# A change to a kernel

A Trainium2 kernel in raw Bass. Each change is traced through the code before it is run; then its result is given, and at the end why.

## The inputs

From the reference program:

~~~python
kernel_name = 'mk_vit_tower_d1_tok_img512_r4_83a207'
~~~

The reference program's inputs, by name, type and shape:

~~~text
x: float32 [64, 3, 112, 112]
L0_tok_W_patch: float32 [768, 128]
L0_tok_b_patch: float32 [128]
L0_tok_pos_embed: float32 [1, 49, 128]
L0_tok_W_coord: float32 [128, 8]
L0_tok_b_coord: float32 [8]
L0_tok_W_spinor: float32 [128, 4]
L0_tok_b_spinor: float32 [4]
L0_tok_W_embed: float32 [8, 128]
L0_tok_b_embed: float32 [128]
L0_tok_ln_gamma: float32 [128]
L0_tok_ln_beta: float32 [128]
L0_tok_W_out: float32 [128, 128]
L0_tok_b_out: float32 [128]
L0_attn_Lambda_re: float32 [128, 64]
L0_attn_Lambda_im: float32 [128, 64]
L0_attn_P: float32 [128, 64, 2]
L0_attn_B: float32 [128, 64, 2]
L0_attn_C: float32 [128, 64, 2]
L0_attn_D: float32 [128]
L0_attn_log_step: float32 [128]
L0_ffn_gate_w: float32 [8, 128]
L0_ffn_gate_b: float32 [8]
L0_ffn_sw1: float32 [2, 512, 128]
L0_ffn_sb1: float32 [2, 512]
L0_ffn_sw2: float32 [2, 128, 512]
L0_ffn_sb2: float32 [2, 128]
L0_ffn_rw1: float32 [8, 512, 128]
L0_ffn_rb1: float32 [8, 512]
L0_ffn_rw2: float32 [8, 128, 512]
L0_ffn_rb2: float32 [8, 128]
~~~

## The kernel

This version passes the check below. Parts that the changes do not touch are left out, as marked.

~~~python
from contextlib import ExitStack
import concourse.bass as bass
from concourse import mybir
F32 = mybir.dt.float32
F32R = mybir.dt.float32r
ALU = mybir.AluOpType
ACT = mybir.ActivationFunctionType
AX = mybir.AxisListType
B, C, IMG, P = 64, 3, 112, 16
NH = IMG // P
L = NH * NH
D = 128
DC, DS = 8, 4
N = 64
F = 512
FO = F // 128
NS, E = 2, 8
NX = NS + E
T = B * L
PAIR = 2 * L
NPAIR = B // 2
GP = 4
GT = GP * PAIR
NG = T // GT
TILES = 4
TI = B // TILES
TR = TI * NH
HR = TR // 2
KT = C * 2
HP = D // 2
CH = HP // TILES
CONV_H = 16
W_CONV = 2 * NX - D // CONV_H
W_OUT = 3
LN_EPS = 1e-5
KIND = 8
V_BPATCH, V_GAMMA, V_BETA, V_RB2 = 0, 1, 2, 3
V_SB2 = V_RB2 + E
V_B1 = V_SB2 + NS
NV = V_B1 + NX * FO
def tower(nc, x, W_patch, b_patch, pos_embed, W_coord, b_coord, W_spinor, b_spinor, W_embed, b_embed,
# ... lines 42 to 44 left out
    with ctx:
        base = (nc.sbuf_base + 31) // 32 * 32
        end = {}
        def place(name, shape, region, dt=F32):
            size = 4
            for n in shape[1:]:
                size *= n
            at = end[region]
            end[region] = (at + size + 31) // 32 * 32
            return nc.alloc_sbuf_tensor_at(name, shape, dt, offset=at)
        def region(name, start, size):
            end[name] = start
            return start + size
        def sem(name):
            return ctx.enter_context(nc.semaphore(name))
        at = base
        SA, SB_, SC, SH = 4 * F * NX * 4, PAIR * D * 4, 2 * NX * F * 4, NPAIR * D * 4
        region("w", at, SA); at = region("a", at, SA)
        region("y", at, SB_); region("cw", at + 2 * T * 4, 0); region("gt", at + 2 * T * 4 + E * GT * 4, 0); region("b1", at, 0); at = region("b", at, SB_)
        region("su", at, SC); region("cv", at, 0); region("st", at, SC); at = region("g", at, SC)
        at = region("h", at, SH)
# ... lines 66 to 69 left out
        patchT = place("patchT", [128, KT, NH, TR], "a")
        xT = [place(f"xT{i}", [D, GT], "a") for i in range(2)]
        xtok = [place(f"xtok{i}", [PAIR, GP, D], "a") for i in range(2)]
        xe = xtok
        xnT = [place(f"xnT{i}", [D, GT], "a") for i in range(2)]
        vrows = place("vrows", [NV, D], "su")
        prow = place("prow", [L, D], "su")
# ... lines 77 to 95 left out
        w1l = place("w1l", [D, NX, F], "w", F32R)
        w2h = place("w2h", [128, NX, FO, D], "w", F32R)
        w2l = place("w2l", [128, NX, FO, D], "w", F32R)
        Tt = place("Tt", [PAIR, PAIR, D], "b")
        yh = place("yh", [D, T], "y", F32R)
        yl = place("yl", [D, T], "y", F32R)
        cwb = place("cwb", [128, E, GT], "cw")
        yt = place("yt", [PAIR, GP, D], "gt")
        y32 = place("y32", [D, GT], "gt")
        lg = place("lg", [PAIR, GP, E], "gt")
        pr = place("pr", [PAIR, GP, E], "gt")
# ... lines 107 to 113 left out
        VR = place("VR", [128, HP, 2 * KIND], "b1")
        VQ = place("VQ", [128, HP, 2 * KIND], "b1")
        bT = place("bT", [128, CH, L], "b1")
        dT = place("dT", [128, CH, L], "b1")
        end["kt"] = end["b1"]
        kt = place("kt", [L, 12, D], "kt")
        RT = place("RT", [128, CH, L], "b1")
        QT = place("QT", [128, CH, L], "b1")
        Vr = place("Vr", [128, HP, KIND], "su")
        Vq = place("Vq", [128, HP, KIND], "su")
        prod = place("prod", [128, 14, HP], "su")
        par = place("par", [128, 8, HP], "b1")
        skip = place("skip", [L, D], "b1")
        assert end["b1"] <= end["b"] - SB_ // 2, (end["b1"], end["b"])
        raw1 = place("raw1", [128, NX * FO, D], "st")
        raw2 = place("raw2", [D, NX, F], "st")
        cv = [place(f"cv{i}", [128, 4 * PAIR], "cv") for i in range(2)]
        gf = [place(f"gf{i}", [128, FO, GT], "g") for i in range(2)]
        gh = [place(f"gh{i}", [128, FO, GT], "g", F32R) for i in range(2)]
        gl = [place(f"gl{i}", [128, FO, GT], "g", F32R) for i in range(2)]
        h = place("h", [PAIR, NPAIR, D], "h")
        u = place("u", [PAIR, NPAIR, D], "u")
        acc = place("acc", [D, GT], "o")
        tmp = [place(f"tmp{i}", [D, GT], "o") for i in range(2)]
        osb = place("osb", [PAIR, GP, D], "o")
        ident = place("ident", [128, 128], "k")
# ... lines 140 to 143 left out
        gwT = place("gwT", [D, E], "k")
        vcol = place("vcol", [D, NV], "k")
        posb = place("posb", [D, L], "k")
        sb2s = place("sb2s", [D, 1], "k")
# ... lines 148 to 168 left out
        kpad = nc.dram_tensor("kpad", [2 * L, D], F32).ap()
        cwd = nc.dram_tensor("cwd", [NG, GP, E, PAIR], F32).ap()
        bank = [ctx.enter_context(nc.psum_tensor(f"bank{i}", [128, 512], F32)) for i in range(8)]
# ... lines 172 to 195 left out
        gate_done, lg_ready, exp_ready, cw_ready, cw_T, cwT_ready = (sem(n) for n in ("gate_done", "lg_ready", "exp_ready", "cw_ready", "cw_T", "cwT_ready"))
        up_done, act_done, split_done, down_done = sem("up_done"), sem("act_done"), sem("split_done"), sem("down_done")
        scaled, added, out_T, out_ready = sem("scaled"), sem("added"), sem("out_T"), sem("out_ready")
        block = ctx.enter_context(nc.Block())
        def weights(i, w1, w2):
            return w1[:, i, :] if i < NX else w2[:, i - NX, :, :].rearrange("p o d -> p (o d)")
        def pairs(k, half):
            return bass.ds(2 * GP * k + GP * half, GP)
        @block.sync
        def _(sp_):
            def load_x(k, c):
                src = x[bass.ds(TI * k, TI), c].rearrange("b (p i) w -> b p (i w)", p=NH)
                sp_.dma_start(Xc[c][:, :], src).then_inc(ld_x[c], 16)
# ... lines 209 to 218 left out
            sp_.wait_ge(st_zero, 16)
            for dst, src in ((raw1[:, 0:NS * FO, :], sw1), (raw1[:, NS * FO:NX * FO, :], rw1)):
                sp_.dma_start(dst, src.rearrange("e (o p) d -> p (e o) d", p=128)).then_inc(ld_raw, 16)
            for dst, src in ((raw2[:, 0:NS, :], sw2), (raw2[:, NS:NX, :], rw2)):
                sp_.dma_start(dst, src.rearrange("e d f -> d e f")).then_inc(ld_raw, 16)
            sp_.wait_ge(st_zero, 16)
            def zero_block(b):
                dst = Tt[(1 - b) * L:(2 - b) * L, b * L:(b + 1) * L, :].rearrange("m l h -> m (l h)")
                sp_.dma_start(dst, kpad[L:2 * L, :].rearrange("l h -> (l h)").unsqueeze(0).broadcast_to([L, L * D])).then_inc(ld_toep, 16)
# ... lines 228 to 236 left out
            def routing(c, first):
                sp_.wait_ge(cwT_ready, c + 1)
                sp_.dma_start(cwd[bass.ds(c, 1)].rearrange("c g e t -> (c g e) t"), cwT[:, :]).then_inc(st_cw, 16)
                sp_.wait_ge(st_cw, 16 * (c + 1))
                for e in range(E):
                    if not first:
                        sp_.wait_ge(scaled, 9 * (c - 1) + e + 2)
                    src = cwd[bass.ds(c, 1), :, e, :].broadcast_to([128, GP, PAIR])
                    sp_.dma_start(cwb[:, e, :].rearrange("p (g t) -> p g t", g=GP), src).then_inc(ld_cw[e], 16)
            def store(c):
                sp_.wait_ge(out_ready, c + 1)
                dst = out.rearrange("b l d -> (b l) d")[bass.ds(GT * c, GT), :].rearrange("(p i) d -> i p d", p=GP)
                sp_.dma_start(dst, osb[:, :, :]).then_inc(st_out, 16)
            routing(0, True)
# ... lines 251 to 253 left out
            store(NG - 1)
            sp_.wait_ge(st_out, 16 * NG)
        @block.gpsimd
        def _(pool):
            nc.gpsimd.memset(skip[:, :], 0.0)
            nc.gpsimd.memset(zeros[:, :], 0.0).then_inc(zero_ready, 1)
            nc.gpsimd.memset(VR[:, :, :], 0.0)
            nc.gpsimd.memset(VQ[:, :, :], 0.0).then_inc(v_zeroed, 1)
            for e in range(E):
                nc.gpsimd.memset(rev[:, e:e + 1], float(E - e))
            nc.gpsimd.memset(none[:, :], 0.0)
            nc.gpsimd.memset(eps[:, :], LN_EPS)
            nc.gpsimd.memset(mhalf[:, :], -0.5).then_inc(pool_const, 1)
            pool.wait_ge(pool_const, 1)
            def inv_std(i, n):
                nc.gpsimd.tensor_tensor(rstd[i][:, 0:n], mv[i][:, 0:n, 1], eps[:, 0:n], ALU.add)
                pool.drain()
                return nc.gpsimd.tensor_tensor(rstd[i][:, 0:n], rstd[i][:, 0:n], mhalf[:, 0:n], ALU.pow)
            for k in range(TILES + 1):
                if k < TILES:
                    pool.wait_ge(rec_ready, k + 1)
                    pool.wait_ge(cauchy_done, k)
                    nc.gpsimd.tensor_tensor(QT[:, :, :], dT[:, :, :], bT[:, :, :], ALU.mult).then_inc(q_ready, 1)
                if k >= 1:
                    pool.wait_ge(stats_ready[1], k)
                    inv_std(1, 2 * GP).then_inc(rstd_ready[1], 1)
                if k < TILES:
                    pool.wait_ge(stats_ready[0], k + 1)
                    inv_std(0, 2 * GP).then_inc(rstd_ready[0], 1)
            def second_norm(c, first):
                pool.wait_ge(stats2, c + 1)
                if not first:
                    pool.wait_ge(y_ready, c)
                inv_std(0, GP)
                pool.drain()
                nc.gpsimd.tensor_tensor(shift[:, :], mv[0][:, 0:GP, 0], rstd[0][:, 0:GP], ALU.mult)
                pool.drain()
                nc.gpsimd.tensor_tensor(shift[:, :], none[:, :], shift[:, :], ALU.subtract).then_inc(rstd2, 1)
            def add_experts(c):
                for e in range(E):
                    pool.wait_ge(scaled, 9 * c + e + 2)
                    nc.gpsimd.tensor_tensor(acc[:, :], acc[:, :], tmp[e % 2][:, :], ALU.add).then_inc(added, 1)
                    pool.drain()
            second_norm(0, True)
            with pool.Fori(0, NG - 1) as c:
                second_norm(c + 1, False)
                add_experts(c)
            add_experts(NG - 1)
        @block.scalar
        def _(act):
            def load(dst, src, s):
                act.dma_start(dst, src).then_inc(s, 16)
            load(ident[:, :], c_ident, ld_par)
            load(lsraw[:, :], log_step.rearrange("(a b) -> a b", b=2), ld_par)
            for dst, src in ((praw, P_), (braw, B_), (craw, C_)):
                load(dst[:, :, :], src.rearrange("(a b) n t -> a (b n) t", b=2), ld_par)
            for dst, src in ((lre, Lambda_re), (lim, Lambda_im)):
                load(dst[:, :], src.rearrange("(a b) n -> a (b n)", b=2), ld_par)
            load(tan2[:, :], c_tan[0:1, :].broadcast_to([128, L]), ld_par)
            load(tcol[:, :], c_tan[1, :].unsqueeze(1), ld_par)
            load(dft[:, :], c_dft, ld_par)
            def rows(v):
                return v.unsqueeze(0)
            for at, src in ((V_BPATCH, rows(b_patch)), (V_GAMMA, rows(ln_gamma)), (V_BETA, rows(ln_beta)), (V_RB2, rb2),
                            (V_SB2, sb2), (V_B1, sb1.rearrange("e (o p) -> (e o) p", p=128)),
                            (V_B1 + NS * FO, rb1.rearrange("e (o p) -> (e o) p", p=128))):
                load(vrows[at:at + src.shape[0], :], src, ld_vec)
            load(prow[:, :], pos_embed[0], ld_vec)
            load(wcrow[:, :], W_coord, ld_vec)
            load(gwrow[:, :], gate_w, ld_vec)
            load(we[:, :], W_embed, ld_vec)
            load(bccol[:, :], b_coord.unsqueeze(1), ld_vec)
            load(Wp[:, :, :], W_patch.rearrange("(t p) d -> p t d", p=128), ld_tok)
            load(wsp[:, :], W_spinor, ld_tok)
            load(wout[:, :], W_out, ld_tok)
            load(brow[:, 0, :], rows(b_embed), ld_tok)
            load(brow[:, 1, :], rows(b_out), ld_tok)
            load(bsp[:, :], rows(b_spinor).broadcast_to([PAIR, DS]), ld_tok)
            load(gbb[:, :], rows(gate_b).broadcast_to([PAIR, E]), ld_tok)
            def copy_patches(k, t):
                for i, (lo, hi) in enumerate(((0, 4), (4, NH))):
                    act.wait_ge(tp_done[i], KT * k + t + 1)
                    nc.scalar.copy(patchT[:, t, lo:hi, :].rearrange("p w r -> p (w r)"),
                                   bank[i][:, 0:(hi - lo) * TR]).then_inc(tp_copied[i], 1)
            def sort_pixels(k, c):
                act.wait_ge(ld_x[c], 16 * (k + 1))
                nc.scalar.copy(Xr[c][:, :, :, :].rearrange("r w i j -> r i w j"),
                               Xc[c][:, :].rearrange("r (i w j) -> r i w j", i=P, w=NH)).then_inc(x_sorted[c], 1)
            def back(k):
                for half in range(2):
                    act.wait_ge(xnT_done[half], k + 1)
                    nc.scalar.activation(xnT[half][:, :], bank[7 - half][:, 0:GT], ACT.Identity, scale=vcol[:, V_GAMMA:V_GAMMA + 1],
                                         bias=vcol[:, V_BETA:V_BETA + 1]).then_inc(xnT_ready[half], 1)
            def back_out(k):
                for half in range(2):
                    act.wait_ge(wout_done[half], k + 1)
                    nc.scalar.copy(h[:, pairs(k, half), :].rearrange("p g d -> p (g d)"), bank[4 + half][0:PAIR, :]).then_inc(h_ready[half], 1)
            def tile(k, first, more):
                for t in range(KT):
                    copy_patches(k, t)
                    if t == 1:
                        act.wait_ge(b_ready, k + 1)
                        nc.scalar.activation(dT[:, :, :], bT[:, :, :], ACT.Square).then_inc(sq_ready, 1)
                    if t == 3 and not first:
                        back(k - 1)
                    if t == 5 and not first:
                        back_out(k - 1)
                    if t % 2 == 1 and more:
                        sort_pixels(k + 1, t // 2)
                for half in range(2):
                    act.wait_ge(a_done[half], k + 1)
                    nc.scalar.copy(xtok[half][:, :, :].rearrange("p g d -> p (g d)"), bank[6 - 4 * half][0:PAIR, :]).then_inc(xtok_ready[half], 1)
                act.wait_ge(cauchy_done, k + 1)
                nc.scalar.copy(kk[:, bass.ds(2 * CH * k, 2 * CH), :].rearrange("p c v -> p (c v)"),
                               bank[3][0:L, 0:2 * CH * KIND]).then_inc(kk_ready, 1)
            for c in range(C):
                sort_pixels(0, c)
            act.wait_ge(ls_T, 1)
            nc.scalar.activation(s2[:, :], bank[4][:, 0:HP], ACT.Exp, scale=-1.0).then_inc(s2_ready, 1)
            tile(0, True, True)
            with act.Fori(1, TILES - 1) as k:
                tile(k, False, True)
            tile(TILES - 1, False, False)
            def high_weights(lo, hi):
                for i in range(lo, hi):
                    act.wait_ge(w_T, i + 1)
                    nc.scalar.copy(weights(i, w1h, w2h), bank[i % 3][:, :]).then_inc(w_hi, 1)
            high_weights(0, W_OUT)
            act.wait_ge(k_T, 1)
            nc.scalar.copy(ksb[:, :], bank[3][0:L, 384:512]).then_inc(k_ready, 1)
            back(TILES - 1)
            back_out(TILES - 1)
            high_weights(W_OUT, NX)
            act.wait_ge(u_ready[0], TILES)
            act.wait_ge(u_ready[1], TILES)
            high_weights(NX, W_CONV)
            for i in range(D // CONV_H):
                act.wait_ge(conv_done, i + 1)
                if i >= 2:
                    act.wait_ge(conv_T, i - 1)
                nc.scalar.copy(cv[i % 2][:, :], bank[3 + 4 * (i % 2)][:, 0:4 * PAIR]).then_inc(conv_copied, 1)
                high_weights(W_CONV + i, W_CONV + i + 1)
            def norm(c, first):
                act.wait_ge(rstd2, c + 1)
                for g in range(GP):
                    last = nc.scalar.activation(yt[:, g, :], h[:, GP * c + g, :], ACT.Identity,
                                                scale=rstd[0][:, g:g + 1], bias=shift[:, g:g + 1])
                last.then_inc(y_ready, 1)
            def high_y(c, first):
                act.wait_ge(y_T, c + 1)
                if not first:
                    act.wait_ge(gate_done, c)
                    act.wait_ge(yl_ready, c)
                nc.scalar.copy(y32[:, :], bank[7][:, 0:GT])
                nc.scalar.copy(yh[:, bass.ds(GT * c, GT)], bank[7][:, 0:GT]).then_inc(yh_ready, 1)
            def exps(c):
                act.wait_ge(lg_ready, c + 1)
                nc.scalar.activation(pr[:, :, :], lg[:, :, :], ACT.Exp).then_inc(exp_ready, 1)
            def chunk(c, first, last):
                for e in range(NX):
                    if e == 4 and not last:
                        norm(c + 1, False)
                    if e == 6 and not last:
                        high_y(c + 1, False)
                    if e == 8 and not last:
                        exps(c + 1)
                    for o in range(FO):
                        act.wait_ge(up_done, FO * NX * c + FO * e + o + 1)
                        if o == 0 and not (first and e < 2):
                            act.wait_ge(split_done, 2 * (NX * c + e - 1))
                        nc.scalar.activation(gf[e % 2][:, o, :], bank[o][:, 0:GT], ACT.Gelu,
                                             bias=vcol[:, V_B1 + FO * e + o:V_B1 + FO * e + o + 1]).then_inc(act_done, 1)
            norm(0, True)
            high_y(0, True)
            exps(0)
            chunk(0, True, False)
            with act.Fori(1, NG - 1) as c:
                chunk(c, False, False)
            chunk(NG - 1, False, True)
        @block.vector
        def _(dve):
            V = nc.vector
            dve.wait_ge(ld_par, 16 * 10)
            V.tensor_copy(lsrep[:, :, :], lsraw[:, :].unsqueeze(2).broadcast_to([HP, 2, N])).then_inc(lsrep_ready, 1)
            dve.wait_ge(par_T, 1)
            V.tensor_copy(par[:, :, :].rearrange("p a b -> p (a b)"), bank[3][:, :])
            dve.drain()
            Pr, Pi, Br, Bi, Cr, Ci, Lr, Li = (par[:, i, :] for i in range(8))
            V.tensor_scalar(a1[:, :], Lr, -1.0, 1e-4, ALU.mult, ALU.max)
            products = [(Cr, Br), (Ci, Bi), (Cr, Bi), (Ci, Br), (Cr, Pr), (Ci, Pi), (Cr, Pi), (Ci, Pr),
                        (Pr, Br), (Pi, Bi), (Pr, Bi), (Pi, Br), (Pr, Pr), (Pi, Pi)]
            for i, (p, q) in enumerate(products):
                V.tensor_tensor(prod[:, i, :], p, q, ALU.mult)
            V.memset(Vr[:, :, KIND - 1], 0.0)
            dve.drain()
            V.tensor_tensor(a2[:, :], a1[:, :], a1[:, :], ALU.mult)
            for i in range(7):
                V.tensor_tensor(Vr[:, :, i], prod[:, 2 * i, :], prod[:, 2 * i + 1, :], ALU.subtract if i in (1, 3, 5) else ALU.add)
            dve.drain()
            V.tensor_copy(Vq[:, :, 0:KIND:2], Vr[:, :, 1:KIND:2])
            V.tensor_scalar(Vq[:, :, 1:KIND:2], Vr[:, :, 0:KIND:2], -1.0, None, ALU.mult)
            dve.drain()
            dve.wait_ge(v_zeroed, 1)
            for b in range(2):
                rows_ = slice(64 * b, 64 * b + 64)
                V.tensor_copy(VR[rows_, :, KIND * b:KIND * (b + 1)], Vr[rows_, :, :])
                V.tensor_copy(VQ[rows_, :, KIND * b:KIND * (b + 1)], Vq[rows_, :, :])
            dve.wait_ge(vec_T, 1)
            dve.wait_ge(ld_vec, 16 * 12)
            V.tensor_copy(vcol[:, :], bank[5][:, 0:NV])
            V.tensor_copy(wcT[:, :], bank[5][0:DC, 128:256])
            V.tensor_copy(gwT[:, :], bank[5][:, 256:256 + E]).then_inc(wcT_ready, 1)
            dve.drain()
            V.tensor_scalar(posb[:, :], bank[5][:, 64:64 + L], vcol[:, V_BPATCH:V_BPATCH + 1], None, ALU.add)
            V.tensor_tensor(sb2s[:, :], vcol[:, V_SB2:V_SB2 + 1], vcol[:, V_SB2 + 1:V_SB2 + 2], ALU.add)
            dve.wait_ge(wce_T, 1)
            dve.wait_ge(ld_tok, 16 * 7)
            V.tensor_copy(wce[:, :], bank[6][:, 0:D])
            V.memset(ones[:, :].bitcast(F32), 1.0)
            V.tensor_tensor(brow[:, 0, :], brow[:, 0, :], bank[6][0:1, D:2 * D], ALU.add).then_inc(tok_const, 1)
            dve.drain()
            V.tensor_copy(bhi[:, :, :], brow[:, :, :])
            dve.drain()
            V.tensor_tensor(blo[:, :, :], brow[:, :, :], bhi[:, :, :].bitcast(F32), ALU.subtract).then_inc(bias_ready, 1)
            dve.wait_ge(s2_ready, 1)
            dve.wait_ge(pool_const, 1)
            dve.drain()
            def over_l(v, k):
                return v[:, bass.ds(CH * k, CH)].unsqueeze(2).broadcast_to([128, CH, L])
            def cauchy_b(k):
                if not isinstance(k, int) or k > 0:
                    dve.wait_ge(q_ready, k)
                V.tensor_tensor(bT[:, :, :], over_l(s2, k), tan2[:, :].unsqueeze(1).broadcast_to([128, CH, L]), ALU.mult)
                dve.drain()
                V.tensor_tensor(bT[:, :, :], bT[:, :, :], over_l(par[:, 7, :], k), ALU.subtract).then_inc(b_ready, 1)
            def cauchy_r(k, first):
                dve.wait_ge(sq_ready, k + 1)
                V.tensor_tensor(dT[:, :, :], dT[:, :, :], over_l(a2, k), ALU.add)
                dve.drain()
                V.reciprocal(dT[:, :, :], dT[:, :, :]).then_inc(rec_ready, 1)
                dve.drain()
                if not first:
                    dve.wait_ge(cauchy_done, k)
                V.tensor_tensor(RT[:, :, :], dT[:, :, :], over_l(a1, k), ALU.mult).then_inc(r_ready, 1)
            def token_stats(i, at, src):
                for g in range(GP):
                    V.bn_stats(st[i][:, at + g, :], src(g))
                dve.drain()
                for g in range(GP):
                    last = V.bn_aggr(mv[i][:, at + g, :], st[i][:, at + g, :])
                return last
            def evacuate_x(k, half, first):
                dve.wait_ge(proj_done[half], k + 1)
                if not first:
                    dve.wait_ge(a_done[half], k)
                V.tensor_tensor(xT[half][:, :].rearrange("p (b h w) -> p b h w", b=HR // NH, h=NH),
                                bank[2 + half][:, 0:GT].rearrange("p (w b h) -> p b h w", w=NH, h=NH),
                                posb[:, :].rearrange("p (h w) -> p h w", h=NH).unsqueeze(1).broadcast_to([D, HR // NH, NH, NH]),
                                ALU.add).then_inc(xT_ready[half], 1)
            def spinors(k):
                dve.wait_ge(a_done[1], k + 1)
                V.tensor_tensor(sp[:, :, :], bank[7][0:PAIR, GT:GT + 2 * GP * DS].rearrange("p (g s) -> p g s", s=DS),
                                bsp[:, :].unsqueeze(1).broadcast_to([PAIR, 2 * GP, DS]), ALU.add)
                dve.drain()
                V.tensor_tensor(sp[:, :, :], sp[:, :, :], sp[:, :, :], ALU.mult)
                dve.drain()
                V.tensor_reduce(k0[:, :], sp[:, :, :], AX.X, ALU.add)
                dve.drain()
            def enhance(k, half):
                dve.wait_ge(xtok_ready[half], k + 1)
                for g in range(GP):
                    last = V.scalar_tensor_tensor(xe[half][:, g, :], bank[4 + half][0:PAIR, g * D:(g + 1) * D],
                                                  k0[:, GP * half + g:GP * half + g + 1], xtok[half][:, g, :], ALU.mult, ALU.add)
                last.then_inc(xtok_used[half], 1)
                dve.drain()
                last = token_stats(0, GP * half, lambda g: xe[half][:, g, :])
                if half == 1:
                    last.then_inc(stats_ready[0], 1)
            def first_norm(k):
                dve.wait_ge(rstd_ready[0], k + 1)
                for half in range(2):
                    for g in range(GP):
                        n = GP * half + g
                        last = V.tensor_scalar(xe[half][:, g, :], xe[half][:, g, :], mv[0][:, n, 0:1], rstd[0][:, n:n + 1],
                                               ALU.subtract, ALU.mult)
                    last.then_inc(xn_ready[half], 1)
            def output_stats(k):
                for half in range(2):
                    dve.wait_ge(h_ready[half], k + 1)
                    last = token_stats(1, GP * half, lambda g: h[:, 2 * GP * k + GP * half + g, :])
                last.then_inc(stats_ready[1], 1)
            def conv_input(k):
                dve.wait_ge(rstd_ready[1], k + 1)
                for half in range(2):
                    for g in range(GP):
                        n = GP * half + g
                        p = 2 * GP * k + n
                        last = V.tensor_scalar(u[:, p, :], h[:, p, :], mv[1][:, n, 0:1], rstd[1][:, n:n + 1], ALU.subtract, ALU.mult)
                    last.then_inc(u_ready[half], 1)
            def at_roots():
                dve.wait_ge(kk_ready, TILES)
                r00, i00, r01, i01, r10, i10, r11, i11 = (kk[:, :, i] for i in range(KIND))
                t = [kt[:, i, :] for i in range(12)]
                def tt(o, a, b, op):
                    V.tensor_tensor(t[o], a, b, op)
                tt(0, r01, r10, ALU.mult); tt(1, i01, i10, ALU.mult); tt(2, r01, i10, ALU.mult); tt(3, i01, r10, ALU.mult)
                V.tensor_scalar(t[4], r11, 1.0, None, ALU.add); tt(5, i11, i11, ALU.mult)
                dve.drain()
                tt(6, t[0], t[1], ALU.subtract); tt(7, t[2], t[3], ALU.add); tt(8, t[4], t[4], ALU.mult)
                dve.drain()
                tt(8, t[8], t[5], ALU.add); tt(0, t[6], t[4], ALU.mult); tt(1, t[7], i11, ALU.mult)
                tt(2, t[7], t[4], ALU.mult); tt(3, t[6], i11, ALU.mult)
                dve.drain()
                V.reciprocal(t[8], t[8]); tt(0, t[0], t[1], ALU.add); tt(2, t[2], t[3], ALU.subtract)
                dve.drain()
                tt(0, t[0], t[8], ALU.mult); tt(2, t[2], t[8], ALU.mult)
                dve.drain()
                tt(0, r00, t[0], ALU.subtract); tt(2, i00, t[2], ALU.subtract)
                dve.drain()
                V.tensor_scalar(t[1], t[2], tcol[:, 0:1], None, ALU.mult); V.tensor_scalar(t[3], t[0], tcol[:, 0:1], None, ALU.mult)
                dve.drain()
                tt(10, t[0], t[1], ALU.subtract)
                V.tensor_tensor(t[11], t[2], t[3], ALU.add).then_inc(at_ready, 1)
            def low_weights(lo, hi):
                for i in range(lo, hi):
                    dve.wait_ge(w_hi, i + 1)
                    V.tensor_tensor(weights(i, w1l, w2l), bank[i % 3][:, :], weights(i, w1h, w2h).bitcast(F32),
                                    ALU.subtract).then_inc(w_lo, 1)
            def tile(k, first, more):
                if not first:
                    first_norm(k - 1)
                cauchy_r(k, first)
                if not first:
                    output_stats(k - 1)
                for half in range(2):
                    evacuate_x(k, half, first)
                spinors(k)
                for half in range(2):
                    enhance(k, half)
                if more:
                    cauchy_b(k + 1)
                if not more:
                    at_roots()
                    first_norm(k)
                    low_weights(0, W_OUT)
                if not first:
                    conv_input(k - 1)
                dve.drain()
            cauchy_b(0)
            tile(0, True, True)
            with dve.Fori(1, TILES - 1) as k:
                tile(k, False, True)
            tile(TILES - 1, False, False)
            output_stats(TILES - 1)
            low_weights(W_OUT, W_OUT + 3)
            conv_input(TILES - 1)
            low_weights(W_OUT + 3, W_CONV)
            for i in range(D // CONV_H):
                low_weights(W_CONV + i, W_CONV + i + 1)
                dve.wait_ge(conv_T, i + 1)
                part = h[:, :, i * CONV_H:(i + 1) * CONV_H]
                V.tensor_tensor(part, part, bank[4 + i % 3][0:PAIR, :].rearrange("p (c g) -> p g c", c=CONV_H),
                                ALU.add).then_inc(conv_read, 1)
            dve.drain()
            def second_stats(c, first):
                if not first:
                    dve.wait_ge(y_ready, c)
                token_stats(0, 0, lambda g: h[:, GP * c + g, :]).then_inc(stats2, 1)
            def low_y(c):
                dve.wait_ge(yh_ready, c + 1)
                span = bass.ds(GT * c, GT)
                V.tensor_tensor(yl[:, span], y32[:, :], yh[:, span].bitcast(F32), ALU.subtract).then_inc(yl_ready, 1)
            def split(c, e, first):
                for p in range(2):
                    dve.wait_ge(act_done, FO * NX * c + FO * e + 2 * p + 2)
                    if p == 0 and not (first and e < 2):
                        dve.wait_ge(down_done, NX * c + e - 1)
                    span = slice(2 * p, 2 * p + 2)
                    V.tensor_copy(gh[e % 2][:, span, :], gf[e % 2][:, span, :])
                    dve.drain()
                    V.tensor_tensor(gl[e % 2][:, span, :], gf[e % 2][:, span, :], gh[e % 2][:, span, :].bitcast(F32),
                                    ALU.subtract).then_inc(split_done, 1)
            def wide(v):
                return v[:, :].unsqueeze(2).broadcast_to([PAIR, GP, E])
            def gate_logits(c):
                dve.wait_ge(gate_done, c + 1)
                V.tensor_tensor(lg[:, :, :], bank[7][0:PAIR, 0:GP * E].rearrange("p (g e) -> p g e", e=E),
                                gbb[:, :].unsqueeze(1).broadcast_to([PAIR, GP, E]), ALU.add)
                dve.drain()
                V.tensor_reduce(red[:, :], lg[:, :, :], AX.X, ALU.max)
                dve.drain()
                V.tensor_tensor(lg[:, :, :], lg[:, :, :], wide(red), ALU.subtract).then_inc(lg_ready, 1)
            def highest(n, src):
                V.tensor_reduce(red[:, :], src[:, :, :], AX.X, ALU.max)
                dve.drain()
                V.tensor_tensor(eq[:, :, :], src[:, :, :], wide(red), ALU.is_equal)
                dve.drain()
                V.tensor_tensor(rank[:, :, :], eq[:, :, :], rev[:, :].unsqueeze(1).broadcast_to([PAIR, GP, E]), ALU.mult)
                dve.drain()
                V.tensor_reduce(red[:, :], rank[:, :, :], AX.X, ALU.max)
                dve.drain()
                V.tensor_tensor(hot[n][:, :, :], rank[:, :, :], wide(red), ALU.is_equal)
                dve.drain()
            def gate_probs(c):
                dve.wait_ge(exp_ready, c + 1)
                V.tensor_reduce(red[:, :], pr[:, :, :], AX.X, ALU.add)
                dve.drain()
                V.reciprocal(red[:, :], red[:, :])
                dve.drain()
                V.tensor_tensor(pr[:, :, :], pr[:, :, :], wide(red), ALU.mult)
                dve.drain()
                highest(0, pr)
            def gate_weights(c):
                V.scalar_tensor_tensor(lg[:, :, :], hot[0][:, :, :], -2.0, pr[:, :, :], ALU.mult, ALU.add)
                dve.drain()
                highest(1, lg)
                V.tensor_tensor(eq[:, :, :], hot[0][:, :, :], hot[1][:, :, :], ALU.add)
                dve.drain()
                V.tensor_tensor(cw[:, :, :], eq[:, :, :], pr[:, :, :], ALU.mult).then_inc(cw_ready, 1)
            def gate_rows(c, first):
                dve.wait_ge(cw_T, c + 1)
                if not first:
                    dve.wait_ge(st_cw, 16 * c)
                V.tensor_copy(cwT[:, :], bank[7][0:GP * E, 0:PAIR]).then_inc(cwT_ready, 1)
            def combine(c, unit, first):
                src = bank[4 + unit % 3][:, 0:GT]
                dve.wait_ge(down_done, NX * c + unit + 2)
                if unit == 0:
                    if not first:
                        dve.wait_ge(out_T, c)
                    V.tensor_scalar(acc[:, :], src, sb2s[:, 0:1], None, ALU.add).then_inc(scaled, 1)
                    return
                e = unit - 1
                dve.wait_ge(ld_cw[e], 16 * (c + 1))
                if not (first and e < 2):
                    dve.wait_ge(added, E * c + e - 1)
                V.scalar_tensor_tensor(tmp[e % 2][:, :], src, vcol[:, V_RB2 + e:V_RB2 + e + 1], cwb[:, e, :],
                                       ALU.add, ALU.mult).then_inc(scaled, 1)
            def output(c, first):
                dve.wait_ge(out_T, c + 1)
                if not first:
                    dve.wait_ge(st_out, 16 * c)
                V.tensor_tensor(osb[:, :, :], bank[7][0:PAIR, :].rearrange("p (g d) -> p g d", g=GP),
                                h[:, bass.ds(GP * c, GP), :], ALU.add).then_inc(out_ready, 1)
            def chunk(c, first, second, last):
                for e in range(NX):
                    split(c, e, first)
                    if e == 0 and first:
                        gate_probs(0)
                        gate_weights(0)
                    if e == 1 and first:
                        gate_rows(0, True)
                    if e == 0 and not first:
                        combine(c - 1, NX - 2, second)
                    if e == 2 and not first:
                        output(c - 1, second)
                    if e >= 2:
                        combine(c, e - 2, first)
                    if not last:
                        if e == 1:
                            second_stats(c + 1, False)
                        if e == 5:
                            low_y(c + 1)
                        if e == 6:
                            gate_logits(c + 1)
                        if e == 7:
                            gate_probs(c + 1)
                        if e == 8:
                            gate_weights(c + 1)
                        if e == 9:
                            gate_rows(c + 1, False)
            second_stats(0, True)
            low_y(0)
            gate_logits(0)
            chunk(0, True, False, False)
            chunk(1, False, True, False)
            with dve.Fori(2, NG - 1) as c:
                chunk(c, False, False, False)
            chunk(NG - 1, False, False, True)
            combine(NG - 1, NX - 2, False)
            output(NG - 1, False)
        @block.tensor
        def _(pe):
            MM, TP = nc.tensor.matmul, nc.tensor.transpose
            def to_columns(dst, src):
                rows_ = src.shape[0]
                return TP(dst, src, ident[0:rows_, 0:rows_])
            pe.wait_ge(ld_par, 16 * 10)
            for i, src in enumerate((praw[:, :, 0], praw[:, :, 1], braw[:, :, 0], braw[:, :, 1], craw[:, :, 0], craw[:, :, 1],
                                     lre[:, :], lim[:, :])):
                last = to_columns(bank[3][:, i * HP:(i + 1) * HP], src)
            last.then_inc(par_T, 1)
            pe.wait_ge(lsrep_ready, 1)
            to_columns(bank[4][:, 0:HP], lsrep[:, :, :].rearrange("p b n -> p (b n)")).then_inc(ls_T, 1)
            pe.wait_ge(ld_vec, 16 * 12)
            to_columns(bank[5][:, 0:NV], vrows[:, :])
            to_columns(bank[5][:, 64:64 + L], prow[:, :])
            to_columns(bank[5][0:DC, 128:256], wcrow[:, :])
            to_columns(bank[5][:, 256:256 + E], gwrow[:, :]).then_inc(vec_T, 1)
            def transpose_patches(k, t, first):
                c, top = t // 2, t % 2
                if top == 0:
                    pe.wait_ge(x_sorted[c], k + 1)
                src = Xr[c][:, :, top * 8:top * 8 + 8, :].rearrange("r w i j -> r w (i j)")
                for i, (lo, hi) in enumerate(((0, 4), (4, NH))):
                    if not (first and t == 0):
                        pe.wait_ge(tp_copied[i], KT * k + t)
                    for w in range(lo, hi):
                        last = to_columns(bank[i][:, (w - lo) * TR:(w - lo + 1) * TR], src[:, w, :])
                    last.then_inc(tp_done[i], 1)
            def project(k, t, first):
                for i in range(2):
                    pe.wait_ge(tp_copied[i], KT * k + t + 1)
                if t == 0 and not first:
                    pe.wait_ge(xtok_ready[1], k)
                    pe.wait_ge(kk_ready, k)
                for half in range(2):
                    last = MM(bank[2 + half][:, 0:GT], Wp[:, t, :], patchT[:, t, :, half * HR:(half + 1) * HR],
                              start=t == 0, stop=t == KT - 1)
                    if t == KT - 1:
                        last.then_inc(proj_done[half], 1)
            def add_bias(dst, i):
                for n, part in enumerate((bhi, blo)):
                    MM(dst[0:PAIR, :], ones[:, :], part[:, i, :].unsqueeze(1).broadcast_to([1, GP, D]), start=n == 0, stop=False)
            def embed(k, half, first):
                pe.wait_ge(xT_ready[half], k + 1)
                if not first:
                    pe.wait_ge(h_ready[half], k)
                    pe.wait_ge(xnT_ready[half], k)
                add_bias(bank[4 + half], 0)
                for g in range(GP):
                    tok = xT[half][:, g * PAIR:(g + 1) * PAIR]
                    MM(bank[4 + half][0:PAIR, g * D:(g + 1) * D], tok, wce[:, :], start=False, stop=g == GP - 1)
                    at = GT + DS * (GP * half + g)
                    MM(bank[7][0:PAIR, at:at + DS], tok, wsp[:, :], start=True, stop=True)
                    last = TP(bank[6 - 4 * half][0:PAIR, g * D:(g + 1) * D], tok, ident[:, :])
                last.then_inc(a_done[half], 1)
            def cauchy(k):
                pe.wait_ge(r_ready, k + 1)
                pe.wait_ge(q_ready, k + 1)
                for i in range(CH):
                    dst = bank[3][0:L, i * 2 * KIND:(i + 1) * 2 * KIND]
                    p = CH * k + i
                    MM(dst, RT[:, i, :], VR[:, p, :], start=True, stop=False)
                    last = MM(dst, QT[:, i, :], VQ[:, p, :], start=False, stop=True)
                last.then_inc(cauchy_done, 1)
            def transpose_norm(k, half):
                pe.wait_ge(xn_ready[half], k + 1)
                if half == 1:
                    pe.wait_ge(xtok_ready[0], k + 1)
                for g in range(GP):
                    last = to_columns(bank[7 - half][:, g * PAIR:(g + 1) * PAIR], xe[half][:, g, :])
                last.then_inc(xnT_done[half], 1)
            def project_out(k, half):
                pe.wait_ge(xnT_ready[half], k + 1)
                pe.wait_ge(xtok_used[half], k + 1)
                add_bias(bank[4 + half], 1)
                for g in range(GP):
                    last = MM(bank[4 + half][0:PAIR, g * D:(g + 1) * D], xnT[half][:, g * PAIR:(g + 1) * PAIR], wout[:, :],
                              start=False, stop=g == GP - 1)
                last.then_inc(wout_done[half], 1)
# ... lines 815 to 840 left out
            def transpose_weights(lo, hi):
                for i in range(lo, hi):
                    if i >= 3:
                        pe.wait_ge(w_lo, i - 2)
                    for o in range(FO):
                        src = raw1[:, i * FO + o, :] if i < NX else raw2[:, i - NX, o * 128:(o + 1) * 128]
                        last = to_columns(bank[i % 3][:, o * 128:(o + 1) * 128], src)
                    last.then_inc(w_T, 1)
            def convolve(i):
                if i >= 2:
                    pe.wait_ge(conv_copied, i - 1)
                for c in range(CONV_H):
                    slot, quarter = c // 4, c % 4
                    last = MM(bank[3 + 4 * (i % 2)][quarter * NPAIR:(quarter + 1) * NPAIR, slot * PAIR:(slot + 1) * PAIR],
                              u[:, :, i * CONV_H + c], Tt[:, :, i * CONV_H + c], start=True, stop=True,
                              tile_position=(0, quarter * NPAIR))
                last.then_inc(conv_done, 1)
            def transpose_conv(i):
                pe.wait_ge(conv_copied, i + 1)
                if i >= 3:
                    pe.wait_ge(conv_read, i - 2)
                for slot in range(4):
                    last = to_columns(bank[4 + i % 3][0:PAIR, slot * 128:(slot + 1) * 128], cv[i % 2][:, slot * PAIR:(slot + 1) * PAIR])
                last.then_inc(conv_T, 1)
# ... lines 865 to 888 left out
            def transpose_y(c, first):
                pe.wait_ge(y_ready, c + 1)
                if first:
                    pe.wait_ge(conv_read, D // CONV_H)
                for g in range(GP):
                    last = to_columns(bank[7][:, g * PAIR:(g + 1) * PAIR], yt[:, g, :])
                last.then_inc(y_T, 1)
            def gate(c):
                pe.wait_ge(yh_ready, c + 1)
                for g in range(GP):
                    last = MM(bank[7][0:PAIR, g * E:(g + 1) * E], y32[:, g * PAIR:(g + 1) * PAIR], gwT[:, :], start=True, stop=True)
                last.then_inc(gate_done, 1)
            def transpose_cw(c):
                pe.wait_ge(cw_ready, c + 1)
                to_columns(bank[7][0:GP * E, 0:PAIR], cw[:, :, :].rearrange("p g e -> p (g e)")).then_inc(cw_T, 1)
            def three(dst, hi_w, lo_w, hi_x, lo_x, start, stop):
                MM(dst, hi_w, hi_x, start=start, stop=False)
                MM(dst, hi_w, lo_x, start=False, stop=False)
                return MM(dst, lo_w, hi_x, start=False, stop=stop)
            def up(c, e, first):
                tok = bass.ds(GT * c, GT)
                for o in range(FO):
                    if not (first and e == 0):
                        pe.wait_ge(act_done, FO * (NX * c + e - 1) + o + 1)
                    blk = slice(o * 128, (o + 1) * 128)
                    three(bank[o][:, 0:GT], w1h[:, e, blk], w1l[:, e, blk], yh[:, tok], yl[:, tok], True, True).then_inc(up_done, 1)
            def down(c, e, first):
                unit = max(e - 1, 0)
                if e != 1 and not (first and unit < 3):
                    pe.wait_ge(scaled, 9 * c + unit - 2)
                for o in range(FO):
                    if o % 2 == 0:
                        pe.wait_ge(split_done, 2 * (NX * c + e) + o // 2 + 1)
                    last = three(bank[4 + unit % 3][:, 0:GT], w2h[:, e, o, :], w2l[:, e, o, :], gh[e % 2][:, o, :], gl[e % 2][:, o, :],
                                 o == 0 and e != 1, o == FO - 1 and e != 0)
                last.then_inc(down_done, 1)
            def output(c, last):
                pe.wait_ge(added, E * (c + 1))
                if not last:
                    pe.wait_ge(cwT_ready, c + 2)
                for g in range(GP):
                    last = TP(bank[7][0:PAIR, g * D:(g + 1) * D], acc[:, g * PAIR:(g + 1) * PAIR], ident[:, :])
                last.then_inc(out_T, 1)
# ... lines 932 to 961 left out
_INS = ["x", "L0_tok_W_patch", "L0_tok_b_patch", "L0_tok_pos_embed", "L0_tok_W_coord", "L0_tok_b_coord",
# ... lines 963 to 967 left out
def kernel(**inputs):
# ... lines 969 to 986 left out
    for name, a in arrays.items():
        args.append(nc.dram_tensor(name, a.shape, _mybir.dt.from_np(a.dtype), kind="ExternalInput").ap())
    args.append(nc.dram_tensor("out", (B, L, D), _mybir.dt.float32, kind="ExternalOutput").ap())
# ... lines 990 to 993 left out
~~~

## The check

Each version is built for the chip and then run in the instruction-level simulator with its race detector on. The run must end, and the outputs must be finite and agree with the reference within bounds. A version can fail by a data race, a semaphore race, a deadlock, NaN or inf, wrong values, a read of memory that it has not written, or a refusal by the build. The simulator fills memory that was never written with NaN and refuses most reads of bytes that still belong to an earlier tile.

## Change 1, to the kernel above

~~~diff
--- before.py
+++ after.py
@@ -421,8 +421,11 @@
                         act.wait_ge(up_done, FO * NX * c + FO * e + o + 1)
                         if o == 0 and not (first and e < 2):
                             act.wait_ge(split_done, 2 * (NX * c + e - 1))
-                        nc.scalar.activation(gf[e % 2][:, o, :], bank[o][:, 0:GT], ACT.Gelu,
-                                             bias=vcol[:, V_B1 + FO * e + o:V_B1 + FO * e + o + 1]).then_inc(act_done, 1)
+                        b1 = vcol[:, V_B1 + FO * e + o:V_B1 + FO * e + o + 1]
+                        gelu = nc.scalar.activation(gf[e % 2][:, o, :], bank[o][:, 0:GT], ACT.Gelu, bias=b1)
+                        if o == FO - 1:
+                            gelu = nc.scalar.activation(gh[e % 2][:, o, :], bank[o][:, 0:GT], ACT.Gelu, bias=b1)
+                        gelu.then_inc(act_done, 1)
             norm(0, True)
             high_y(0, True)
             exps(0)
@@ -629,7 +632,8 @@
                     if p == 0 and not (first and e < 2):
                         dve.wait_ge(down_done, NX * c + e - 1)
                     span = slice(2 * p, 2 * p + 2)
-                    V.tensor_copy(gh[e % 2][:, span, :], gf[e % 2][:, span, :])
+                    own = slice(2 * p, 2 * p + 2 - p)
+                    V.tensor_copy(gh[e % 2][:, own, :], gf[e % 2][:, own, :])
                     dve.drain()
                     V.tensor_tensor(gl[e % 2][:, span, :], gf[e % 2][:, span, :], gh[e % 2][:, span, :].bitcast(F32),
                                     ALU.subtract).then_inc(split_done, 1)
~~~

### Trace

1. The diff, in order.
   - Hunk 1, ACT `chunk`: the bias is named `b1`. For `o == 3` a second Gelu of `bank[3]` goes to `gh[e % 2][:, 3, :]` (F32R), and `act_done` moves to it.
   - Hunk 2, DVE `split`: `own` is 0:2 for p=0 and 2:3 for p=1. DVE no longer copies slot 3; the subtract still spans 2:4.

2. Count of `act_done`. For o = 0, 1, 2 the single Gelu increments; for o = 3 only the second does. That is four per expert and 40 per chunk. PE waits `FO * (NX * c + e - 1) + o + 1`, so 4 for expert 1, o=3, and 84 for c=2, e=1, o=3. All values keep their meaning.

3. Does PE overwrite `bank[3]` between the two Gelus? `up(e+1)`, o=3, waits for the increment on the second one. ACT is strict FIFO, so the first read is finished too. The bank stays held for both.

4. Is every gh slot written before `gl` and `down` read it? With p=0, `own` = slice(0,2). With p=1, `own` = slice(2,3), and slot 3 is ACT's. The p=1 wait is `act_done >= 4e+4`, reached by the gh write; gf slot 3 was written just before it on the same FIFO queue. The subtract at p=1 therefore sees gf and gh slot 3. `split_done` follows it, and `down` waits `2*(NX*c+e)+2` at o=2, so PE sees the ACT write through DVE.

5. Values and legality. ScalarE reads PSUM and writes SBUF; an F32R output of an ACT copy already exists in `yh`. Both Gelus take the same bank and bias, so gh is the rounded form of gf, as the copy gave. `gl = gf - gh` is unchanged in meaning.

6. Can ACT overwrite slot 3 while DVE still reads it for expert e-2? ACT waits `split_done >= 2 * (NX * c + e - 1)` at o=0: e=2 gives 2, split(0) complete; c=1, e=0 gives 18, split(0,8) complete, also buffer 0; c=15, e=9 gives 316, split through (15,7). Closed for DVE.

7. Can ACT overwrite slot 3 while PE's `down(e-2)` still reads it? DVE guarded its copy with `down_done >= NX*c+e-1`; the ACT write has no such wait. What remains is `up_done >= 4*(NX*c+e)+4`. Matmuls complete in program order, as the Trainium skill's TensorE page states, so this closes if PE issues `down(e-2)` before `up(e)`, o=3. The PE driver loop is left out, so that order is not printed.

8. What do printed lines say about it? DVE at trip e runs split(e), then `combine(c, e-2)`, waiting `down_done >= NX*c+e`, meaning down(e-1). For e=2 that is 2: down(0) and down(1). This suits up(e), down(e-1), up(e+1): up(2) then follows down(0). An order with up(e) before down(e-2) is not excluded by the waits, since up(3) needs only act(2), but it would hold DVE at combine for another whole up. The two-deep gh ring fits the one-expert lag as well. At the chunk border, up(c,0) before down(c-1,9) still follows down(c-1,8), which read gh[0].

9. Does the early gh write hit aliased bytes? `su`, `cv`, `st` and `g` all start at one address. gf takes 2*6272 = 12544 bytes; gh[0] slot 3 is 17248..18816, inside raw1 (0..20480); gh[1] slot 3 is 23520..25088, inside raw2. Their readers are PE weight transposes, needed for w1 and w2 before the convolution's end; `w_T` through all 20 blocks feeds ACT's own `high_weights`, which precedes chunk 0. The prod and Vr accesses on DVE precede the final `conv_read`, which PE waits for in the first `transpose_y`, and ACT follows `y_T`. The cv bytes (0..3136) do not reach gh.

10. New cycle? ACT gains no wait; DVE and PE lose none. The extra Gelu only lengthens ACT's trip, and norm, high_y and exps keep their places. No deadlock arises.

11. Weighing: counts, rounding, first writes and aliasing close. The riskiest access is the ACT write of `gh[e % 2][:, 3, :]` against `down(e-2)`; `act.wait_ge(up_done, FO * NX * c + FO * e + o + 1)` closes it under the one-expert lag that the combine waits suggest. The forecast is a pass, with a data race as the alternative if the unseen loop lags by two.

Verdict before the run: it passes the check (chance of passing: 77 in 100).

### Result

The version passed the check.

## Why change 1 passed

A near version deadlocked:

~~~text
DeadlockException: Deadlock detected!
simulate(): machine quiescent with 14 timeline(s) still parked — deadlock:
  The program has branches, so an instruction said to be still to come may never run.
  Core 0: PE is stuck at I-3613 (Matmult, kernel.py:744): y_ready (Sem187) is 1 and must be >= 2. Everything found on this core that adds to it has run; ACT I-765 (Activation, kernel.py:399) is the last in program order.
  Core 0: PL is stuck at I-418 (TensorTensor, kernel.py:295): scaled (Sem201) is 3 and must be >= 4. DVE I-1859 (TensorScalarPtr, kernel.py:694) would add 1, but comes 1 instruction after I-1858, where DVE is stuck; 32 more instructions would add to it.
[cut]
~~~

From that version to this one:

~~~diff
--- before.py
+++ after.py
@@ -423,8 +423,8 @@
                             act.wait_ge(split_done, 2 * (NX * c + e - 1))
                         b1 = vcol[:, V_B1 + FO * e + o:V_B1 + FO * e + o + 1]
-                        last = nc.scalar.activation(gf[e % 2][:, o, :], bank[o][:, 0:GT], ACT.Gelu, bias=b1)
+                        gelu = nc.scalar.activation(gf[e % 2][:, o, :], bank[o][:, 0:GT], ACT.Gelu, bias=b1)
                         if o == FO - 1:
-                            last = nc.scalar.activation(gh[e % 2][:, o, :], bank[o][:, 0:GT], ACT.Gelu, bias=b1)
-                        last.then_inc(act_done, 1)
+                            gelu = nc.scalar.activation(gh[e % 2][:, o, :], bank[o][:, 0:GT], ACT.Gelu, bias=b1)
+                        gelu.then_inc(act_done, 1)
             norm(0, True)
             high_y(0, True)
~~~

The easiest place to break was the Python name holding the new instruction. In ACT, `chunk(c, first, last)` uses its parameter in `if e == 4 and not last:`, and again at e == 6 and e == 8. The passing version binds the Gelu to `gelu`, so `last` remains the flag and `norm(c + 1, False)`, `high_y` and `exps` are emitted.

The near version wrote `last = nc.scalar.activation(...)`. After expert 0, `last` held an instruction object, evidently truthy, so all three calls were skipped. The message fits: `y_ready` "is 1 and must be >= 2", and ACT I-765, the last adder in program order, has run. Only `norm(0, True)` added to it. PE stopped at I-3613, likely in the next chunk's `transpose_y`; DVE and Pool starved behind it, with `scaled` at 3.

The deciding rule is Python scoping in the code. The other risk, ACT's `gh` slot 3 write against PE's `down(e-2)`, is bounded by `act.wait_ge(up_done, ...)` plus PE's issue order. That order is not printed; the run's race detector found nothing against it. The Trainium skill states that matmuls complete in program order.

On a chip. No chip run of this version is shown, and a pass in the simulator leaves that open.

The trace in hindsight. Steps 7 and 8 decided the forecast, resting on the left-out PE loop and a guess at its one-expert lag; the pass supports that order in the simulator. Step 6 is false: "c=15, e=9 gives 316, split through (15,7)". With T = 3136 and GT = 392, NG is 8, so the last trip is c=7, e=9: the wait is 156, through split(7,7). The conclusion stands. Step 10 kept "norm, high_y and exps keep their places" without testing the reason, the `gelu` name against the parameter `last`. The act_done count of 40 per chunk, the 84, and the byte ranges 17248..18816 and 23520..25088 recount correctly.

To carry over. When a change binds a new instruction to a local name inside a helper that emits code, check that the name is not a parameter tested later in the same loop; also check the added engine's write to a shared buffer against every earlier reader.
